# A change to a kernel

A Trainium2 kernel in raw Bass. Each change is traced through the code before it is run; then its result is given, and at the end why.

## The inputs

From the reference program:

~~~python
kernel_name = 'mk_flamingo_gated_d4_seqx_r8_dc3a0c'
~~~

The reference program's inputs, by name, type and shape:

~~~text
x: float32 [8, 128, 128]
ctx_1024: float32 [8, 128, 128]
_lenS2: int32 [8]
mask_BxSxS2_bf0: bool [8, 128, 128]
mask_BxSxS2_ik0: int32 [8, 128, 128]
g_xattn: float32 [4]
g_ffn: float32 [4]
L0_xattn_Wq: float32 [16, 64, 128]
L0_xattn_Wk: float32 [16, 64, 128]
L0_xattn_Wv: float32 [16, 64, 128]
L0_xattn_Wo: float32 [128, 1024]
L0_ffn_w_gate: float32 [512, 128]
L0_ffn_w_up: float32 [512, 128]
L0_ffn_w_down: float32 [128, 512]
L1_xattn_w_q: float32 [128, 128]
L1_xattn_w_k: float32 [128, 128]
L1_xattn_w_v: float32 [128, 128]
L1_xattn_w_o: float32 [128, 128]
L1_xattn_b_o: float32 [128]
L1_ffn_Wg: float32 [128, 8]
L1_ffn_W1: float32 [8, 128, 512]
L1_ffn_b1: float32 [8, 512]
L1_ffn_W2: float32 [8, 512, 128]
L1_ffn_b2: float32 [8, 128]
L2_xattn_W: float32 [128, 128]
L2_xattn_b: float32 [128]
L2_ffn_W_fc: float32 [512, 128]
L2_ffn_ln_w: float32 [512]
L2_ffn_ln_b: float32 [512]
L2_ffn_W_proj: float32 [128, 512]
L3_xattn_w_q: float32 [128, 128]
L3_xattn_b_q: float32 [128]
L3_xattn_w_k: float32 [128, 128]
L3_xattn_b_k: float32 [128]
L3_xattn_w_v: float32 [128, 128]
L3_xattn_b_v: float32 [128]
L3_xattn_w_o: float32 [128, 128]
L3_xattn_b_o: float32 [128]
L3_ffn_norm1_w: float32 [128]
L3_ffn_w1: float32 [512, 128]
L3_ffn_act_scale: float32 [1]
L3_ffn_act_bias: float32 [1]
L3_ffn_norm2_w: float32 [512]
L3_ffn_w2: float32 [128, 512]
~~~

## The kernel

This version passes the check below. Parts that the changes do not touch are left out, as marked.

~~~python
from contextlib import ExitStack
import concourse.bass as bass
from concourse import mybir
F32 = mybir.dt.float32
BF16 = mybir.dt.bfloat16
I32 = mybir.dt.int32
U8 = mybir.dt.uint8
U32 = mybir.dt.uint32
ALU = mybir.AluOpType
ACT = mybir.ActivationFunctionType
AX = mybir.AxisListType
P = 128
B = 8
N = B * P
H = 16
DK0 = 64
DK = P // H
GH = 4
G = H // GH
VW = DK + 1
VW0 = DK0 + 1
F = 512
FT = F // P
NE = 8
# ... lines 25 to 27 left out
SP_ = -(-CAP // SC)
SLOT = SC * SP_
REGION = N
NEG = -1e30
MAGIC = 1.5 * 2 ** 23
# ... lines 33 to 44 left out
TERNARY = ["gateT", "upT", "downT", "fcT", "projT", "w1T", "w2T"]
class Item:
    def __init__(self, b, rep):
        self.b, self.rep, self.k = b, rep, rep % 2
    def back(self, n):
        return Item(self.b - n, self.rep - n) if self.rep - n >= 0 else None
class Event:
    def __init__(self, sem, per, base):
        self.sem, self.per, self.base = sem, per, base
# ... lines 54 to 66 left out
def walk(eng, plan, stages, before={}, after={}, run=lambda layer, fn, it, *args: fn(it, *args)):
    def stage(layer, s, loop, lag, fn, *args):
        rep = s - lag
# ... lines 70 to 75 left out
    def slot(layer, s, entries, loop=None):
# ... lines 77 to 82 left out
    def single(layer, s, loop=None):
# ... lines 84 to 106 left out
EXPERT_BUFS = 5
A0, F0, A1, ROUTE, MOE, A2, F2, A3, F3 = range(9)
LAG = [3, 2, 3, 2, 3, 3, 3, 3, 3]
KIND = ["att", "ffn", "att", "route", "moe", "att_2", "ffn_2", "att", "ffn"]
SIDE = [0, 1, 0, 1, None, 2, 3, 0, 1]
# ... lines 112 to 114 left out
def build(nc, packs, rows_d, mask0_d, mask1_d, lens_d, experts_d, xrows_d, yrows_d, out_d):
    with ExitStack() as ctx:
        def sb(name, shape, dt=F32):
            return ctx.enter_context(nc.sbuf_tensor(name, shape, dt))
        def sem(name):
            return ctx.enter_context(nc.semaphore(name))
# ... lines 121 to 129 left out
        col = {}
        packed = []
        for n, pack in enumerate(PACKS):
# ... lines 133 to 135 left out
            for name, w in pack.items():
                col[name] = tile[:, at:at + w]
                at += w
        x_sb = col["x"].rearrange("p (b d) -> p b d", b=B)
        ctxT = col["ctxT"].rearrange("p (b t) -> p b t", b=B)
        ctx_tok = col["ctx"].rearrange("p (b d) -> p b d", b=B)
        ident = col["ident"]
        ones = col["ones"]
# ... lines 144 to 146 left out
        tanh_g = sb("tanh_g", [P, 8])
# ... lines 148 to 167 left out
        qz = sb("qz", [P, 2, F])
# ... lines 169 to 189 left out
        hid_f2, hT_f2 = qT[:, :, 0:F], qT[:, :, F:2 * F]
        prob = sb("prob", [P, 2, F])
        probT = sb("probT", [P, 2, F])
# ... lines 193 to 197 left out
        minus_magic = sb("minus_magic", [P, 1])[:, 0:1]
        xm = sb("xm", [P, 2, P])
        xqT = sb("xqT", [P, 2, P], BF16)
        qs = sb("qs", [P, 2, 8])
        hs = sb("hs", [P, 2, 8])
        hid = sb("hid", [P, 2, F])
        hid2 = sb("hid2", [P, 2, F])
        sg = sb("sg", [P, 2, F])
        hqT = sb("hqT", [P, 2, F], BF16)
        tern = {n: sb(f"t_{n}", [P, F], F32 if n in ("fcT", "projT") else BF16) for n in TERNARY}
        tmp_t = sb("tmp_t", [P, 2, F])
        asum = sb("asum", [P, len(TERNARY)])
        wmean = sb("wmean", [P, len(TERNARY)])
        winv = sb("winv", [P, len(TERNARY)])
        projw = sb("projw", [P, F])
# ... lines 213 to 226 left out
        k4 = {A1: moe_rows[:, :].rearrange("p (n f) -> p n f", f=F), A3: kz[:, :, :].rearrange("p k (n f) -> p (k n) f", f=F)}
        K4_BUFS = {A1: NE * SC * P // F, A3: B}
# ... lines 229 to 232 left out
        hT = kz[:, :, :].rearrange("p k (t n) -> p k t n", t=FT)[:, :, :, 0:SLOT]
        bank = [ctx.enter_context(nc.psum_tensor(f"bank{i}", [P, 512], F32)) for i in range(8)]
        S_BANK, T_BANK, O_BANK, R_BANK = (0, 1), (2, 3), (4, 5), (6, 7)
        KV_BANK = (T_BANK + O_BANK, S_BANK + T_BANK)
# ... lines 237 to 239 left out
        lens_loaded, kv_loaded = sem("lens_loaded"), sem("kv_loaded")
        ctx_loaded = [sem(f"ctx_loaded{n}") for n in range(2)]
        expert_loaded = [sem(f"expert_loaded{e}") for e in range(NE)]
        rows_clear, rows_zeroed = sem("rows_clear"), sem("rows_zeroed")
        scattered = sem("scattered")
        x_loaded = [sem(f"x_loaded{e}") for e in range(NE)]
        y_stored = [sem(f"y_stored{k}") for k in range(2)]
        y_fetched = [sem(f"y_fetched{b}") for b in range(B)]
        stored = sem("stored")
        pool_const = sem("pool_const")
        tern_dve = sem("tern_dve")
        kv_pe = sem("kv_pe")
# ... lines 252 to 257 stand in the diff
        fold_dve = sem("fold_dve")
        fold_pe = sem("fold_pe")
        crow_clear = sem("crow_clear")
        route_dve = sem("route_dve")
        route_act = sem("route_act")
        att = dict(ln=3, rs=2, xt=1, xt_sb=1, scores=G, shifted=2 * G, probs=G, probsT=G, probsT_sb=G, pv=G, y=1, resid=1)
        ffn = dict(ln=3, rs=2, xt=1, xt_sb=1, ht=1, ht_sb=1, y=1, resid=1)
        E = {
            A0: events(A0, **att, kps=2, k_sb=2, qps=2, q_sb=2, vps=2, v_sb=2, norm=2 * G, ot=2, ot_sb=2),
            F0: events(F0, **ffn, gate=1, up=1, tanh=1, gate_sb=1, up_sb=1, quant=5, hid=7),
            A1: events(A1, **att, q=1, q_sb=G, k4=1, norm=2, ot=1, ot_sb=1),
            ROUTE: events(ROUTE, ln=3, rs=2, xt=1, xt_sb=1, logits=1, lg=4, before=1, places=1, row=2),
            MOE: events(MOE, xt=1, xt_sb=1, h=FT, gelu=FT, y=1, yt_sb=1, yb=1, y_sb=2),
            A2: events(A2, sum=2, ln=3, rs=2, xt=1, xt_sb=1, scores=1, shift=2, probs=1, probsT=1, probsT_sb=1, pv=1,
                       norm=2, ot=1, ot_sb=1, y=1, resid=1),
            F2: events(F2, **ffn, up=1, gelu=1, hid=3, rs_hid=2),
            A3: events(A3, **att, q=1, q_sb=G, k4=1, norm=2, ot=1, ot_sb=1),
            F3: events(F3, **ffn, quant=8, rq=2, up=1, relu=1, squared=1, biased=1, sumsq=1, hw=1, rh=2, hq=7),
        }
        emptied = {
# ... lines 278 to 282 left out
            (F0, "xt"): ("xt_sb", 1), (F0, "gate"): ("gate_sb", 1), (F0, "up"): ("up_sb", 1), (F0, "ht"): ("ht_sb", 1),
            (F0, "y"): ("resid", 1),
            (F3, "xt"): ("xt_sb", 1), (F3, "up"): ("relu", 1), (F3, "ht"): ("ht_sb", 1), (F3, "y"): ("resid", 1),
            (F2, "xt"): ("xt_sb", 1), (F2, "up"): ("gelu", 1), (F2, "ht"): ("ht_sb", 1), (F2, "y"): ("resid", 1),
# ... lines 287 to 299 left out
        for t in range(FT):
            emptied[MOE, f"h{t}"] = ("gelu", t + 1)
        def wait(eng, layer, name, item, j=None):
            if item is not None:
                ev = E[layer][name]
                eng.wait_ge(ev.sem, ev.at(item, j))
        def bank_of_xt(layer):
            return S_BANK[0] if layer == A2 else R_BANK[0]
        def mine_of(layer):
            return slice(P, 2 * P) if layer == A2 else slice(0, P)
        bank_of_up = {F0: T_BANK[1], F2: T_BANK[1], F3: T_BANK[1]}
        bank_of_ht = {F0: T_BANK[1], F2: T_BANK[0], F3: T_BANK[0]}
# ... lines 312 to 314 left out
        def _(sp):
            end = sum(PACK_FIRST.values()) - 4 * P
            x_at, ctx_at = end - 2 * N, end - N
            def load_first(lo, hi, done):
                sp.dma_start(packed[0][:, lo:hi], packs[0][:, lo:hi]).then_inc(done, 16)
            load_first(0, x_at + 2 * P, loaded[0])
            load_first(ctx_at, ctx_at + 2 * P, ctx_loaded[0])
            def load_att0(n):
                part = slice(H * DK0 * n, H * DK0 * n + H * DK0)
                sp.dma_start(packed[1][:, part], packs[1][:, part]).then_inc(att0_loaded[n], 16)
# ... lines 325 to 370 left out
        def _(pool):
# ... lines 372 to 378 left out
            pool.tensor_copy(identb[:, :], ident).then_inc(pool_const, 1)
# ... lines 380 to 382 left out
            def masks():
                pool.wait_ge(loaded[2], 16)
                pool.tensor_copy(utrib[:, :], col["utri"]).then_inc(pool_const, 1)
                pool.wait_ge(mask1_loaded, 16)
                pool.tensor_scalar(neg1[:, :, :], mask1_i32[:, :, :], 0.0, NEG, ALU.is_equal, ALU.mult).then_inc(pool_const, 1)
# ... lines 388 to 390 left out
                pool.tensor_scalar(qneg[:, :], lens_f[:, :], col["piota"], NEG, ALU.is_le, ALU.mult).then_inc(pool_const, 1)
                pool.wait_ge(pool_const, 7)
                for b in range(B):
                    pool.tensor_scalar(neg2[:, b, :], col["kiota"], lens_f[:, b:b + 1], qneg[:, b:b + 1], ALU.is_ge,
                                       ALU.mult).then_inc(pool_const, 1)
            def inverse_root(it, layer, name, out, src, scale, eps):
                ev = E[layer][name]
                pool.tensor_scalar(out, src, scale, eps, ALU.mult, ALU.add).then_inc(ev.sem, 1)
                pool.wait_ge(ev.sem, ev.at(it, 1))
                pool.tensor_tensor(out, out, minus_half, ALU.pow).then_inc(ev.sem, 1)
            def rs(it, layer):
                wait(pool, layer, "ln", it, 2)
                inverse_root(it, layer, "rs", rstd[SIDE[layer]][:, it.k, 0:1], mv[SIDE[layer]][:, it.k, 1:2], 1.0, LN_EPS)
            def rs_hid(it):
# ... lines 405 to 413 stand in the diff
            def mask_keys(it, layer, kT):
                if it.rep == 0:
                    pool.wait_ge(kv_act, 2 if layer == A1 else 6)
                    if layer == A1:
                        pool.wait_ge(rows_zeroed, 48)
                    else:
                        wait(pool, MOE, "y", Item(NE - 1, NE - 1))
                n = K4_BUFS[layer]
                wait(pool, layer, "scores", it.back(n))
                pool.tensor_tensor(k4[layer][:, it.b % n, :].rearrange("p (h t) -> p h t", h=GH),
                                   kT[:, bass.ds(it.b, 1), :].to_broadcast([P, GH, P]),
                                   col["hmask"].rearrange("p (h a) -> p h a", a=1).to_broadcast([P, GH, P]),
                                   ALU.mult).then_inc(E[layer]["k4"].sem, 1)
# ... lines 427 to 446 left out
            stages = {
# ... lines 448 to 454 left out
                F3: [[None, None, None],
                     [(0, rs, F3), (0, rms, 'quant', 1, qs, P, 'rq'), None],
                     [None, None, None],
                     [(1, weigh), (1, rms, 'sumsq', 1, hs, F, 'rh'), None]],
# ... lines 459 to 461 left out
        def _(act):
            def evac(dst, src, layer, name, **kw):
                act.activation(dst, src, ACT.Identity if kw else ACT.Copy, **kw).then_inc(E[layer][name].sem, 1)
            def xt_sb(it, layer):
                wait(act, layer, "xt", it)
                evac(xnT[SIDE[layer]][:, it.k, :], bank[bank_of_xt(layer)][:, 0:P], layer, "xt_sb")
            def exps(it, layer, g):
                wait(act, layer, "shifted", it, 2 * g + 2)
                act.activation(prob[:, g % 2, :], prob[:, g % 2, :], ACT.Exp,
                               scale=float(DK0 if layer == A0 else DK) ** -0.5).then_inc(E[layer]["probs"].sem, 1)
            def probsT_sb(it, layer, g):
                wait(act, layer, "probsT", it, g + 1)
                evac(probT[:, g % 2, :], bank[T_BANK[g % 2]][:, :], layer, "probsT_sb")
            def k_sb(it, c):
                wait(act, A0, "kps", it, c + 1)
                evac(kz[:, it.k, 512 * c:512 * c + 512], bank[R_BANK[AT0[f"k{c}"]]][:, :], A0, "k_sb")
            def q_sb0(it, c):
                wait(act, A0, "qps", it, c + 1)
                evac(qT[:, it.k, 512 * c:512 * c + 512], bank[R_BANK[AT0[f"q{c}"]]][:, :], A0, "q_sb")
            def q_sb(it, layer):
                wait(act, layer, "q", it)
                for g in range(G):
                    mine = slice(GH * DK * g, GH * DK * g + GH * DK)
                    kw = dict(bias=col["bq_3"][mine]) if layer == A3 else {}
                    evac(qz[mine, it.k, P * g:P * g + P], bank[R_BANK[1]][mine, 0:P], layer, "q_sb", **kw)
            def ot_sb(it, layer):
                wait(act, layer, "ot", it)
                evac(oT[:, it.k, mine_of(layer)], bank[R_BANK[0]][:, 0:P], layer, "ot_sb")
            def exps2(it):
                wait(act, A2, "scores", it)
                wait(act, A2, "shift", it)
                act.activation(prob2[:, it.k, :], bank[S_BANK[1]][:, 0:P], ACT.Exp, bias=mx2[:, it.k, 1:2],
                               scale=float(P) ** -0.5, accum_out=rden2[:, it.k, 1:2]).then_inc(E[A2]["probs"].sem, 1)
            def probsT_sb2(it):
                wait(act, A2, "probsT", it)
                evac(probT2[:, it.k, :], bank[O_BANK[it.k]][:, 0:P], A2, "probsT_sb")
            def xq_sb(it, layer):
# ... lines 499 to 504 stand in the diff
                wait(act, F0, "gate", it)
                wait(act, F0, "quant", it)
                wait(act, F0, "hid", it.back(2))
                act.activation(sg[:, it.k, :], bank[T_BANK[0]][:, :], ACT.Tanh, scale=qs[:, it.k, 3:4]
                               ).then_inc(E[F0]["tanh"].sem, 1)
                evac(hid[:, it.k, :], bank[T_BANK[0]][:, :], F0, "gate_sb", scale=qs[:, it.k, 3:4])
            def up_sb(it):
                wait(act, F0, "up", it)
                wait(act, F0, "ht", it.back(2))
                evac(hid2[:, it.k, :], bank[bank_of_up[F0]][:, :], F0, "up_sb", scale=qs[:, it.k, 4:5])
            def relu3(it):
# ... lines 516 to 534 stand in the diff
                act.activation(hid_f2[:, it.k, :], bank[bank_of_up[F2]][:, :], ACT.Gelu).then_inc(E[F2]["gelu"].sem, 1)
            def hT_sb2(it):
                wait(act, F2, "ht", it)
                evac(hT_f2[:, it.k, :], bank[bank_of_ht[F2]][:, :], F2, "ht_sb")
            def gelu_e(it):
                wait(act, MOE, "y", it.back(2))
                for t in range(FT):
                    wait(act, MOE, "h", it, t + 1)
                    act.activation(hT[:, it.k, t, :], bank[t][:, 0:SLOT], ACT.Gelu_apprx_tanh,
                                   bias=expert[it.b % EXPERT_BUFS][:, F + t:F + t + 1]).then_inc(E[MOE]["gelu"].sem, 1)
            def yt_sb(it):
                if it.rep == 0:
                    act.wait_ge(loaded[4], 16)
                wait(act, MOE, "yb", it.back(2))
                wait(act, MOE, "y", it)
                evac(yT[:, it.k, :], bank[O_BANK[it.k]][:, 0:SLOT], MOE, "yt_sb", bias=col["b2T"][:, it.b:it.b + 1])
            def kv_sb(n, c):
                kT, va = ((kT_1, va_1), (kT_3, va_3))[n]
                kw = dict(bias=col["bk_3"]) if n else {}
                half = slice(4 * (c % 2), 4 * (c % 2) + 4)
                act.wait_ge(kv_pe, 4 * n + c + 1)
                if c < 2:
                    act.activation(kT[:, half, :].rearrange("p b t -> p (b t)"), bank[KV_BANK[n][c]][:, :],
                                   ACT.Identity if kw else ACT.Copy, **kw).then_inc(kv_act, 1)
# ... lines 559 to 564 left out
            def prepare():
                act.wait_ge(loaded[0], 16)
                act.activation(tanh_g[:, :], col["gates"], ACT.Tanh).then_inc(gates_ready, 1)
# ... lines 568 to 606 left out
        def _(pe):
# ... lines 608 to 611 left out
            def claim(it, layer, piece):
                found = before_in_bank(layer, piece, it.rep)
                if found is None:
                    return
                pl, pp, pb = found
                name, j = emptied[pl, pp]
                if pl != layer:
                    wait(pe, pl, name, Item(pb, pb), j)
                    if isinstance(it.b, int):
                        return
                    pl, pp, pb = before_in_bank(layer, piece, it.rep + 2)
                    pb -= 2
                    name, j = emptied[pl, pp]
                    assert pl == layer and E[layer][name].at(Item(pb, pb), j) > 0
                wait(pe, layer, name, Item(it.b + (pb - it.rep), pb), j)
            def bank_of(layer, piece, b):
# ... lines 628 to 630 left out
                if layer in (A0, A1, A3):
                    if piece[0] == "s":
                        return S_BANK[int(piece[1]) % 2]
# ... lines 634 to 638 left out
                if layer == A2:
                    return {"xt": S_BANK[0], "ot": 6, "y": 7, "s": S_BANK[1], "t": O_BANK[k], "pv": O_BANK[k]}[piece]
                if layer == ROUTE:
                    return {"xt": R_BANK[0], "lg": T_BANK[1], "places": R_BANK[0]}[piece]
                return {"xt": R_BANK[0], "gate": T_BANK[0], "up": bank_of_up[layer], "ht": bank_of_ht[layer],
                        "y": bank_of_y[layer]}[piece]
            def xt(it, layer):
                wait(pe, layer, "ln" if layer not in (F0, F3) else "quant", it)
                claim(it, layer, "xt")
                src = xn_all[:, it.b, :] if layer == ROUTE else (xm if layer in (F0, F3) else xn[SIDE[layer]])[:, it.k, :]
                pe.transpose(bank[bank_of_xt(layer)][:, 0:P], src, ident).then_inc(E[layer]["xt"].sem, 1)
            def row_scores0(it, c):
                for a in range(2):
                    claim(it, A0, f"s{2 * c + a}")
# ... lines 653 to 659 left out
                for t in range(4):
                    cols = slice(512 * c + P * t, 512 * c + P * t + P)
                    for a in range(2):
                        rows = slice(64 * a, 64 * a + 64)
                        mm_ = pe.matmul(bank[S_BANK[a]][:, P * t:P * t + P], qT[rows, it.k, cols], kz[rows, it.k, cols],
                                        start=False, stop=(t == 3))
                        if t == 3:
                            mm_.then_inc(E[A0]["scores"].sem, 1)
            def scores(it, layer, g):
                claim(it, layer, f"s{g}")
                out = bank[S_BANK[g % 2]]
# ... lines 671 to 678 left out
                mm_ = pe.matmul(out[:, :], qz[:, it.k, P * g:P * g + P], k4[layer][:, it.b % K4_BUFS[layer], :],
                                start=neg is None, stop=True)
                mm_.then_inc(E[layer]["scores"].sem, 1)
            def probsT(it, layer, g):
# ... lines 683 to 685 left out
                claim(it, layer, f"t{g}")
                for j in range(GH):
                    mm_ = pe.transpose(bank[T_BANK[g % 2]][:, P * j:P * j + P], prob[:, g % 2, P * j:P * j + P], ident)
                mm_.then_inc(E[layer]["probsT"].sem, 1)
            def pv(it, layer, g):
                wait(pe, layer, "probsT_sb", it, g + 1)
                if layer == A0:
# ... lines 693 to 695 left out
                    claim(it, layer, f"pv{g}")
                elif g == 0:
                    claim(it, layer, "pv0")
                for j in range(GH):
                    h = GH * g + j
                    if layer == A0:
                        h = 8 * (g // 2) + 2 * j + g % 2
                        mm_ = pe.matmul(bank[O_BANK[g % 2]][:, VW0 * j:VW0 * j + VW0], probT[:, g % 2, P * j:P * j + P],
                                        va0[:, it.k, h, :], start=True, stop=True)
                    else:
                        va = va_1 if layer == A1 else va_3
                        mm_ = pe.matmul(bank[O_BANK[it.k]][:, VW * h:VW * h + VW], probT[:, g % 2, P * j:P * j + P],
                                        va[:, bass.ds(it.b, 1), h, :], start=True, stop=True)
                mm_.then_inc(E[layer]["pv"].sem, 1)
            def proj0(it, which, c):
# ... lines 711 to 717 left out
                claim(it, A0, piece)
                out = bank[bank_of(A0, piece, it.rep)]
                if which == "v":
                    mm_ = pe.matmul(out[:, :], ctxT[:, it.b, :], col["wvT_0"][:, 512 * c:512 * c + 512], start=True, stop=True)
                else:
                    w = col["wkT_0" if which == "k" else "wqT_0"]
                    for t in range(4):
                        rhs = ctxT[:, bass.ds(it.b, 1), :] if which == "k" else xnT[0][:, it.k:it.k + 1, :]
                        mm_ = pe.matmul(out[:, P * t:P * t + P].rearrange("p (a n) -> p a n", a=1),
                                        w[:, 512 * c + P * t:512 * c + P * t + P], rhs, start=True, stop=True)
                mm_.then_inc(E[A0][which + "ps"].sem, 1)
            def ot0(it, c):
                wait(pe, A0, "norm", it, 4 * c + 4)
                piece = f"ot{c}"
                claim(it, A0, piece)
                out = bank[bank_of(A0, piece, it.rep)]
                for t in range(4):
                    mm_ = pe.transpose(out[:, P * t:P * t + P], o_n[:, it.k, 512 * c + P * t:512 * c + P * t + P], ident)
                mm_.then_inc(E[A0]["ot"].sem, 1)
            def y0(it):
# ... lines 738 to 740 left out
                claim(it, A0, "y")
                out = bank[R_BANK[1]][:, 0:P]
                for t in range(8):
                    mm_ = pe.matmul(out, oT[:, it.k, P * t:P * t + P], col["woT_0"][:, P * t:P * t + P],
                                    start=(t == 0), stop=(t == 7))
                mm_.then_inc(E[A0]["y"].sem, 1)
            def q(it, layer):
                wait(pe, layer, "xt_sb", it)
                claim(it, layer, "q")
                pe.matmul(bank[R_BANK[1]][:, 0:P], col["wqT_1" if layer == A1 else "wqT_3"], xnT[0][:, it.k, :],
                          start=True, stop=True).then_inc(E[layer]["q"].sem, 1)
            def ot(it, layer):
                wait(pe, layer, "norm", it)
                claim(it, layer, "ot")
                pe.transpose(bank[R_BANK[0]][:, 0:P], o_n[:, it.k, mine_of(layer)], ident).then_inc(E[layer]["ot"].sem, 1)
            def y(it, layer):
                n = {A1: 1, A2: 2, A3: 3}[layer]
                claim(it, layer, "y")
                out = bank[R_BANK[1]][:, 0:P]
                pe.matmul(out, ones, col[f"bo_{n}"], start=True, stop=False)
                wait(pe, layer, "ot_sb", it)
                pe.matmul(out, oT[:, it.k, mine_of(layer)], col[f"woT_{n}"], start=False, stop=True).then_inc(E[layer]["y"].sem, 1)
            def scores2(it):
                wait(pe, A2, "xt_sb", it)
                claim(it, A2, "s")
                if it.rep == 0:
                    pe.wait_ge(pool_const, 7 + B)
                out = bank[S_BANK[1]][:, 0:P].rearrange("p (a n) -> p a n", a=1)
                pe.matmul(out, identb[:, :], neg2[:, bass.ds(it.b, 1), :], start=True, stop=False)
                pe.matmul(out, xnT[SIDE[A2]][:, it.k, :], ctxT[:, bass.ds(it.b, 1), :], start=False, stop=True
                          ).then_inc(E[A2]["scores"].sem, 1)
            def probsT2(it):
                wait(pe, A2, "probs", it)
                claim(it, A2, "t")
                pe.transpose(bank[O_BANK[it.k]][:, 0:P], prob2[:, it.k, :], ident).then_inc(E[A2]["probsT"].sem, 1)
            def pv2(it):
                wait(pe, A2, "probsT_sb", it)
                claim(it, A2, "pv")
                pe.matmul(bank[O_BANK[it.k]][:, 0:P].rearrange("p (a n) -> p a n", a=1), probT2[:, it.k, :],
                          ctx_tok[:, bass.ds(it.b, 1), :], start=True, stop=True).then_inc(E[A2]["pv"].sem, 1)
# ... lines 781 to 790 stand in the diff
                    wait(pe, layer, "hid", it)
                claim(it, layer, "ht")
                for t in range(FT):
                    mm_ = pe.transpose(bank[bank_of_ht[layer]][:, P * t:P * t + P], src[:, it.k, P * t:P * t + P], ident)
                mm_.then_inc(E[layer]["ht"].sem, 1)
            def y_ffn(it, layer, w):
                wait(pe, layer, "ht_sb", it)
                claim(it, layer, "y")
                out = bank[bank_of(layer, "y", it.rep)][:, 0:P]
                if layer == F2:
# ... lines 801 to 806 stand in the diff
            def logits(it):
                wait(pe, ROUTE, "xt_sb", it)
                claim(it, ROUTE, "lg")
                pe.matmul(bank[T_BANK[1]][:, 0:NE], xnT[1][:, it.k, :], col["wg"], start=True, stop=True
                          ).then_inc(E[ROUTE]["logits"].sem, 1)
            def xt_e(it):
                pe.wait_ge(x_loaded[it.b], 16)
                claim(it, MOE, "xt")
                for c in range(SC):
                    mm_ = pe.transpose(bank[R_BANK[0]][:, SP_ * c:SP_ * c + SP_], x_in[0:SP_, it.b, P * c:P * c + P],
                                       ident[0:SP_, 0:SP_])
                mm_.then_inc(E[MOE]["xt"].sem, 1)
            def hidden(it, piece):
                t = int(piece[1])
                claim(it, MOE, piece)
# ... lines 822 to 828 left out
            def down(it):
                claim(it, MOE, "y")
                w = expert[it.b % EXPERT_BUFS]
                for t in range(FT):
                    wait(pe, MOE, "gelu", it, t + 1)
                    mm_ = pe.matmul(bank[O_BANK[it.k]][:, 0:SLOT], w[:, F + FT + P * t:F + FT + P * t + P], hT[:, it.k, t, :],
                                    start=(t == 0), stop=(t == FT - 1))
                mm_.then_inc(E[MOE]["y"].sem, 1)
            def y_back(it):
                wait(pe, MOE, "yt_sb", it)
                claim(it, MOE, "yb")
                for c in range(SC):
                    mm_ = pe.transpose(bank[R_BANK[1]][0:SP_, P * c:P * c + P], yT[:, it.k, SP_ * c:SP_ * c + SP_], ident)
                mm_.then_inc(E[MOE]["yb"].sem, 1)
            def kv(n, c):
                first = 4 * (c % 2)
                out = bank[KV_BANK[n][c]]
                if c < 2:
                    mm_ = pe.matmul(out[:, :], col["wkT_3" if n else "wkT_1"],
                                    ctxT[:, first:first + 4, :].rearrange("p b t -> p (b t)"), start=True, stop=True)
                else:
# ... lines 850 to 852 left out
                    for b in range(4):
                        mm_ = pe.matmul(out[:, P * b:P * b + P], ctxT[:, first + b, :], col["wvT_13"][:, P * n:P * n + P],
                                        start=not n, stop=(not n or b == 3))
                mm_.then_inc(kv_pe, 1)
# ... lines 857 to 879 left out
            def places(it):
                claim(it, ROUTE, "places")
# ... lines 882 to 886 left out
            def fold():
                pe.wait_ge(tern_dve, 3 * len(TERNARY))
                wait(pe, MOE, "y_sb", Item(NE - 1, NE - 1))
                for t in range(FT):
                    mm_ = pe.matmul(bank[R_BANK[1]][0:1, 0:P], col["lnb_2"][:, t:t + 1], tern["projT"][:, P * t:P * t + P],
                                    start=(t == 0), stop=(t == FT - 1))
                mm_.then_inc(fold_pe, 1)
# ... lines 894 to 899 left out
            stages = {
# ... lines 901 to 904 left out
                F0: [[(2, y_ffn, F0, tern['downT']), (1, up, F0, 'up', tern['upT'][:, :], xqT)],
                     [],
                     [None, None, (0, xt, F0), (1, ht, F0)],
                     [(0, up, F0, 'gate', tern['gateT'][:, :], xqT), None]],
# ... lines 909 to 918 left out
                F2: [[None, (3, y_ffn, F2, projw)],
                     [None, None, (1, up, F2, 'up', tern['fcT'][:, :], xnT[SIDE[F2]])],
                     [None, None, None, (2, ht, F2)],
# ... lines 922 to 958 left out
            walk(pe, PLAN, stages,
                 before={(MOE, 0): kv3, (A0, 3): weight_sums, (F0, 0): ternary_ready(3), (A2, 0): fold,
                         (F2, 0): lambda: pe.wait_ge(fold_dve, FT + 1)})
        @block.vector
        def _(dve):
            def chain(layer, name, it, start=0):
                ev = E[layer][name]
                count = [start]
                def do(ins, hold=True):
                    ins.then_inc(ev.sem, 1)
                    count[0] += 1
                    yield
                    if hold:
                        dve.wait_ge(ev.sem, ev.at(it, count[0]))
# ... lines 973 to 989 left out
            def ln(it, layer):
                k = it.k
                wait(dve, layer, "rs", it)
                if it.rep >= 2:
                    wait(dve, layer, "xt", it.back(2))
# ... lines 995 to 1000 left out
                yield from do(dve.tensor_scalar(out, xs(it), mv[z][:, k, 0:1], rstd[z][:, k, 0:1], ALU.subtract, ALU.mult),
                   hold=layer in (F0, F3))
            def resid(it, layer):
# ... lines 1004 to 1008 left out
                dve.scalar_tensor_tensor(xs(it), out, tanh_g[:, n:n + 1], xs(it), ALU.mult, ALU.add
                                         ).then_inc(E[layer]["resid"].sem, 1)
            def resid_q(it, layer):
                wait(dve, layer, "y", it)
                scale = hs[:, it.k, 7:8]
                out = bank[bank_of_y[layer]][:, 0:P].rearrange("p (a n) -> p a n", a=1)
                dve.scalar_tensor_tensor(xs(it), out, scale, xs(it), ALU.mult, ALU.add).then_inc(E[layer]["resid"].sem, 1)
            def shifted(it, layer, g):
                src = bank[S_BANK[g % 2]][:, :].rearrange("p (h t) -> p h t", h=GH)
# ... lines 1018 to 1020 left out
                yield from do(dve.tensor_reduce(m, src, AX.X, ALU.max))
                if g >= 2 or it.rep >= 1:
                    wait(dve, layer, "probsT", it, g - 1)
                yield from do(dve.tensor_tensor(prob[:, g % 2, :].rearrange("p (h t) -> p h t", h=GH), src,
                                     m.rearrange("p (h a) -> p h a", a=1).to_broadcast([P, GH, P]), ALU.subtract),
                   hold=False)
            def v_sb(it, c):
# ... lines 1028 to 1030 left out
                wait(dve, A0, "pv", it.back(2), 2 * c + 2)
                dve.tensor_copy(va0[:, it.k, 8 * c:8 * c + 8, 0:DK0], bank[R_BANK[AT0[f"v{c}"]]][:, :].rearrange(
                    "p (h n) -> p h n", h=8)).then_inc(E[A0]["v_sb"].sem, 1)
            def ot_sb0(it, c):
                wait(dve, A0, "ot", it, c + 1)
                if c == 0:
                    wait(dve, A0, "y", it.back(2))
                dve.tensor_copy(oT[:, it.k, 512 * c:512 * c + 512], bank[R_BANK[AT0[f"ot{c}"]]][:, :]).then_inc(E[A0]["ot_sb"].sem, 1)
            def norm0(it, g):
                src = bank[O_BANK[g % 2]][:, 0:GH * VW0].rearrange("p (h n) -> p h n", h=GH)
# ... lines 1041 to 1043 left out
                yield from do(dve.reciprocal(r, src[:, :, DK0:VW0]))
                if g == 0:
                    wait(dve, A0, "ot", it.back(2))
                half = o_n[:, it.k, 512 * (g // 2):512 * (g // 2) + 512].rearrange("p (h a n) -> p h a n", h=GH, a=2)
                yield from do(dve.tensor_tensor(half[:, :, g % 2, :], src[:, :, 0:DK0], r.to_broadcast([P, GH, DK0]), ALU.mult), hold=False)
            def norm(it, layer):
                src = bank[O_BANK[it.k]][:, 0:H * VW].rearrange("p (h n) -> p h n", h=H)
# ... lines 1051 to 1053 left out
                yield from do(dve.reciprocal(r, src[:, :, DK:VW]))
                wait(dve, layer, "ot", it.back(2))
                yield from do(dve.tensor_tensor(o_n[:, it.k, 0:P].rearrange("p (h n) -> p h n", h=H), src[:, :, 0:DK],
                                     r.to_broadcast([P, H, DK]), ALU.mult), hold=False)
            def shift2(it):
                wait(dve, A2, "scores", it)
                wait(dve, A2, "probs", it.back(2))
                do = chain(A2, "shift", it)
                yield from do(dve.tensor_reduce(mx2[:, it.k, 0:1], bank[S_BANK[1]][:, 0:P], AX.X, ALU.max))
                yield from do(dve.tensor_scalar(mx2[:, it.k, 1:2], mx2[:, it.k, 0:1], -float(P) ** -0.5, None, ALU.mult), hold=False)
            def norm2(it):
# ... lines 1065 to 1067 left out
                yield from do(dve.reciprocal(rden2[:, it.k, 0:1], rden2[:, it.k, 1:2]))
                wait(dve, A2, "ot", it.back(2))
                yield from do(dve.tensor_scalar(o_n[:, it.k, P:2 * P], bank[O_BANK[it.k]][:, 0:P], rden2[:, it.k, 0:1], None, ALU.mult),
                   hold=False)
            def quant0(it):
# ... lines 1073 to 1076 left out
                wait(dve, F0, "up_sb", it.back(2))
                yield from do(dve.tensor_reduce(qs[:, k, 0:1], xn[1][:, k, :], AX.X, ALU.max, apply_absolute_value=True))
                yield from do(dve.tensor_scalar(qs[:, k, 1:2], qs[:, k, 0:1], 1e-5, 1.0 / 127.0, ALU.max, ALU.mult))
                yield from do(dve.reciprocal(qs[:, k, 2:3], qs[:, k, 1:2]))
                yield from do(dve.tensor_scalar(qs[:, k, 3:5], wmean[:, 0:2], qs[:, k, 1:2], None, ALU.mult))
                wait(dve, F0, "xt", it.back(2))
                yield from do(dve.tensor_scalar(xm[:, k, :], xn[1][:, k, :], qs[:, k, 2:3], MAGIC, ALU.mult, ALU.add))
            def hid0(it):
                k = it.k
                wait(dve, F0, "up_sb", it)
                do = chain(F0, "hid", it)
                yield from do(dve.scalar_tensor_tensor(hid[:, k, :], sg[:, k, :], 1.0, hid[:, k, :], ALU.add, ALU.mult))
                yield from do(dve.tensor_tensor(hid[:, k, :], hid[:, k, :], hid2[:, k, :], ALU.mult))
                yield from do(dve.tensor_reduce(hs[:, k, 0:1], hid[:, k, :], AX.X, ALU.max, apply_absolute_value=True))
                yield from do(dve.tensor_scalar(hs[:, k, 1:2], hs[:, k, 0:1], 1e-5, 1.0 / 127.0, ALU.max, ALU.mult))
                yield from do(dve.reciprocal(hs[:, k, 2:3], hs[:, k, 1:2]))
                yield from do(dve.tensor_scalar(hs[:, k, 7:8], hs[:, k, 1:2], wmean[:, 2:3], tanh_g[:, 4:5], ALU.mult, ALU.mult))
                yield from do(dve.tensor_scalar(hid2[:, k, :], hid[:, k, :], hs[:, k, 2:3], MAGIC, ALU.mult, ALU.add))
            def rms_quant(do, v, wm, xw):
                yield from do(dve.tensor_scalar(v[:, 5:6], v[:, 1:2], v[:, 4:5], 1e-5, ALU.mult, ALU.max))
                yield from do(dve.reciprocal(v[:, 6:7], v[:, 5:6]))
                yield from do(dve.tensor_scalar(v[:, 6:7], v[:, 6:7], v[:, 4:5], 127.0, ALU.mult, ALU.mult))
                yield from do(dve.tensor_scalar(v[:, 3:4], v[:, 5:6], wm, 1.0 / 127.0, ALU.mult, ALU.mult))
                yield from do(dve.tensor_scalar(xw, xw, v[:, 6:7], MAGIC, ALU.mult, ALU.add))
            def quant3(it):
                k = it.k
                do = chain(F3, "quant", it)
                wait(dve, F3, "xt", it.back(2))
                wait(dve, F3, "relu", it.back(2))
                yield from do(dve.tensor_tensor_reduce(xm[:, k, :], xn[1][:, k, :], xn[1][:, k, :], 1.0, 0.0, ALU.mult, ALU.add, qs[:, k, 0:1]))
                yield from do(dve.tensor_tensor(xm[:, k, :], xn[1][:, k, :], col["nw1"], ALU.mult))
                yield from do(dve.tensor_reduce(qs[:, k, 1:2], xm[:, k, :], AX.X, ALU.max, apply_absolute_value=True))
            def scale3(it):
                do = chain(F3, "quant", it, 3)
                k = it.k
                wait(dve, F3, "rq", it)
                yield from rms_quant(do, qs[:, k, :], wmean[:, 5:6], xm[:, k, :])
# ... lines 1114 to 1120 stand in the diff
                yield from do(dve.tensor_reduce(hs[:, k, 1:2], hid2[:, k, :], AX.X, ALU.max, apply_absolute_value=True))
                wait(dve, F3, "rh", it)
                yield from rms_quant(do, hs[:, k, :], wmean[:, 6:7], hid2[:, k, :])
                yield from do(dve.tensor_scalar(hs[:, k, 7:8], hs[:, k, 3:4], tanh_g[:, 7:8], None, ALU.mult))
            def hid2_stats(it):
                k = it.k
                wait(dve, F2, "gelu", it)
                do = chain(F2, "hid", it)
                yield from do(dve.bn_stats(stats_h[:, k, :], hid_f2[:, k, :]))
                yield from do(dve.bn_aggr(mv_h[:, k, :], stats_h[:, k, :]), hold=False)
            def hid2_ln(it):
                k = it.k
                do = chain(F2, "hid", it, 2)
                wait(dve, F2, "rs_hid", it)
                yield from do(dve.tensor_scalar(hid_f2[:, k, :], hid_f2[:, k, :], mv_h[:, k, 0:1], rstd[SIDE[F2]][:, k, 1:2], ALU.subtract, ALU.mult),
                   hold=False)
            def choose(it):
# ... lines 1138 to 1140 left out
                src = bank[T_BANK[1]][:, 0:NE]
                yield from do(dve.max(top[:, b, :], src))
                yield from do(dve.max_index(topi[:, b, :], top[:, b, :], src))
                eiota = col["eiota"].rearrange("p (k e) -> p k e", k=1).to_broadcast([P, TOPK, NE])
                yield from do(dve.tensor_tensor(oh[:, b, :, :], eiota, topi[:, b, 0:TOPK].rearrange("p (k a) -> p k a", a=1
                                                ).to_broadcast([P, TOPK, NE]), ALU.is_equal))
                yield from do(dve.tensor_tensor(chosen[:, b, :], oh[:, b, 0, :], oh[:, b, 1, :], ALU.add))
                if b == 0:
                    dve.tensor_scalar(before_b[:, 0, :], col["eiota"], float(REGION // P), None, ALU.mult
                                      ).then_inc(E[ROUTE]["before"].sem, 1)
                if b + 1 < B:
                    wait(dve, ROUTE, "before", it)
                    dve.tensor_tensor(before_b[:, b + 1, :], before_b[:, b, :], chosen[:, b, :], ALU.add
                                      ).then_inc(E[ROUTE]["before"].sem, 1)
            def row_numbers(it):
# ... lines 1156 to 1158 left out
                yield from do(dve.tensor_tensor(oh[:, it.b, :, :], oh[:, it.b, :, :], got, ALU.mult))
                yield from do(dve.tensor_reduce(row_of[:, it.b, :], oh[:, it.b, :, :], AX.X, ALU.max), hold=False)
            def weigh_experts():
                first = top[:, :, 0:1].to_broadcast([P, B, TOPK])
                rt.do(dve.tensor_tensor(w_tok[:, :, :], top[:, :, 0:TOPK], first, ALU.subtract), hold=False)
                for k in range(2):
                    rt.do(dve.memset(y_out[:, k, P * (SC - 1):P * SC], 0.0), hold=False)
            def share_experts():
                dve.wait_ge(route_act, 1)
                rt.do(dve.tensor_reduce(gsum[:, :], w_tok[:, :, :], AX.X, ALU.add))
                rt.do(dve.reciprocal(gsum[:, :], gsum[:, :]))
                rt.do(dve.tensor_tensor(w_tok[:, :, :], w_tok[:, :, :], gsum[:, :].rearrange("p (b k) -> p b k", k=1
                                        ).to_broadcast([P, B, TOPK]), ALU.mult))
                rt.do(dve.tensor_scalar(w_tok[:, :, :], w_tok[:, :, :], tanh_g[:, 5:6], None, ALU.mult))
            def xeT_sb(it):
                wait(dve, MOE, "xt", it)
                wait(dve, MOE, "h", it.back(2))
                dve.tensor_copy(xeT[:, it.k, :], bank[R_BANK[0]][:, 0:SLOT]).then_inc(E[MOE]["xt_sb"].sem, 1)
            def y_sb(it):
# ... lines 1178 to 1180 left out
                for rows, part in ((SP_, slice(0, P * (SC - 1))), (CAP - SP_ * (SC - 1), slice(P * (SC - 1), P * SC))):
                    dve.tensor_copy(y_out[0:rows, it.k, part], bank[R_BANK[1]][0:rows, part]).then_inc(E[MOE]["y_sb"].sem, 1)
            def moe_sum(it):
                dve.wait_ge(y_fetched[it.b], 16 * TOPK)
                do = chain(A2, "sum", it)
                for j in range(TOPK):
                    yield from do(dve.scalar_tensor_tensor(x_sb[:, it.b, :], y_got[:, it.b, j, :], w_tok[:, it.b, j:j + 1],
                                                           x_sb[:, it.b, :], ALU.mult, ALU.add))
# ... lines 1189 to 1191 left out
            class Count:
                def __init__(self, s):
                    self.s, self.n = s, 0
                def do(self, ins, hold=True):
                    ins.then_inc(self.s, 1)
                    self.n += 1
                    if hold:
                        dve.wait_ge(self.s, self.n)
            rt = Count(route_dve)
            sums, ternary = Count(wsum_dve), Count(tern_dve)
            def weights(it):
                for n in {1: range(0, 4), 2: range(4, 7)}.get(it.rep, ()):
                    dve.wait_ge(loaded[3], 16)
                    sums.do(dve.tensor_reduce(asum[:, n:n + 1], col[TERNARY[n]], AX.X, ALU.add, apply_absolute_value=True),
                            hold=False)
                    yield
                for n in {3: range(0, 3), 4: [3], 5: [4], 6: [5], 7: [6]}.get(it.rep, ()):
                    t = tmp_t[:, n % 2, :]
                    ternary.do(dve.tensor_scalar(t, col[TERNARY[n]], winv[:, n:n + 1], -1.0, ALU.mult, ALU.max), hold=False)
                    yield
                    dve.wait_ge(tern_dve, ternary.n)
                    ternary.do(dve.tensor_scalar(t, t, 1.0, MAGIC, ALU.min, ALU.add), hold=False)
                    yield
                    dve.wait_ge(tern_dve, ternary.n)
                    ternary.do(dve.tensor_scalar(tern[TERNARY[n]][:, :], t, MAGIC, None, ALU.subtract), hold=False)
                    yield
            def neg_mask(it):
                if it.rep == 0:
                    dve.wait_ge(mask0_loaded, 16)
                    dve.scalar_tensor_tensor(neg0[:, :, :], mask0_u8[:, :, :], NEG,
                                             col["causal"].rearrange("p (a t) -> p a t", a=1).to_broadcast([P, B, P]),
                                             ALU.mult, ALU.min).then_inc(prep_dve, 1)
            def means():
                dve.wait_ge(wsum_pe, 1)
                sums.do(dve.tensor_scalar(wmean[:, :], bank[R_BANK[0]][:, 0:len(TERNARY)], 1.0 / (P * F), None, ALU.mult))
                sums.do(dve.tensor_scalar(wmean[:, 0:3], wmean[:, 0:3], 1e-5, None, ALU.max), hold=False)
                sums.do(dve.tensor_scalar(wmean[:, 3:5], wmean[:, 3:5], 1e-6, None, ALU.add), hold=False)
                sums.do(dve.tensor_scalar(wmean[:, 5:7], wmean[:, 5:7], 1e-5, None, ALU.max))
                sums.do(dve.reciprocal(winv[:, :], wmean[:, :]))
                sums.do(dve.tensor_scalar(wmean[:, 0:1], wmean[:, 0:1], 0.5, None, ALU.mult))
                assert sums.n == RED_DONE
            def fold():
                fd = Count(fold_dve)
                dve.wait_ge(tern_dve, 3 * len(TERNARY))
                for t in range(FT):
# ... lines 1237 to 1241 left out
            def prepare():
                dve.memset(minus_magic, -MAGIC).then_inc(prep_dve, 1)
# ... lines 1244 to 1283 left out
def kernel(**inputs):
# ... lines 1285 to 1289 left out
    part = np.arange(P)
# ... lines 1291 to 1300 left out
    cols = dict(
# ... lines 1302 to 1304 left out
        ident=np.eye(P, dtype=f), ones=np.ones((P, P), f),
# ... lines 1306 to 1313 left out
        act_sb=everywhere(np.concatenate([a["L3_ffn_act_scale"], a["L3_ffn_act_bias"]])),
# ... lines 1315 to 1340 left out
~~~

## The check

Each version is built for the chip and then run in the instruction-level simulator with its race detector on. The run must end, and the outputs must be finite and agree with the reference within bounds. A version can fail by a data race, a semaphore race, a deadlock, NaN or inf, wrong values, a read of memory that it has not written, or a refusal by the build. The simulator fills memory that was never written with NaN and refuses most reads of bytes that still belong to an earlier tile.

## Change 1, to the kernel above

~~~diff
--- before.py
+++ after.py
@@ -252,6 +252,9 @@
         kv_act = sem("kv_act")
         prep_dve = sem("prep_dve")
         gates_ready = sem("gates_ready")
+        half_dve, half_pe = sem("half_dve"), sem("half_pe")
+        HALF = slice(0, F // 2), slice(F // 2, F)
+        HALF_SUM, HALF_QUANT, HALF_COPIED = 7, 12, 14
         cleared = sem("cleared")
         wsum_dve = sem("wsum_dve")
         wsum_pe = sem("wsum_pe")
@@ -405,9 +408,14 @@
                 wait(pool, F2, "hid", it, 2)
                 inverse_root(it, F2, "rs_hid", rstd[SIDE[F2]][:, it.k, 1:2], mv_h[:, it.k, 1:2], 1.0, LN_EPS)
             def rms(it, src, j, v, n, name):
-                wait(pool, F3, src, it, j)
+                if name == "rh" and it.rep == B - 1:
+                    pool.wait_ge(half_dve, HALF_SUM)
+                else:
+                    wait(pool, F3, src, it, j)
                 inverse_root(it, F3, name, v[:, it.k, 4:5], v[:, it.k, 0:1], 1.0 / n, 1e-8)
             def weigh(it):
+                if it.rep == B - 1:
+                    return
                 wait(pool, F3, "biased", it)
                 wait(pool, F3, "ht", it.back(2))
                 pool.tensor_tensor(hid2[:, it.k, :], hid[:, it.k, :], col["nw2"], ALU.mult).then_inc(E[F3]["hw"].sem, 1)
@@ -499,6 +507,10 @@
                 wait(act, layer, "xt", it)
                 evac(xqT[:, it.k, :], bank[R_BANK[0]][:, 0:P], layer, "xt_sb", bias=minus_magic)
             def hq_sb(it, layer):
+                if layer == F3 and it.rep == B - 1:
+                    act.wait_ge(half_pe, 2)
+                    evac(hqT[:, it.k, HALF[0]], bank[bank_of_ht[F3]][:, HALF[0]], F3, "ht_sb", bias=minus_magic)
+                    return
                 wait(act, layer, "ht", it)
                 evac(hqT[:, it.k, :], bank[bank_of_ht[layer]][:, :], layer, "ht_sb", bias=minus_magic)
             def half_gate(it):
@@ -516,19 +528,21 @@
                 k = it.k
                 wait(act, F3, "up", it)
                 wait(act, F3, "quant", it)
-                act.activation(sg[:, k, :], bank[bank_of_up[F3]][:, :], ACT.Relu, scale=qs[:, k, 3:4]
+                part = HALF[0] if it.rep == B - 1 else slice(0, F)
+                act.activation(sg[:, k, part], bank[bank_of_up[F3]][:, part], ACT.Relu, scale=qs[:, k, 3:4]
                                ).then_inc(E[F3]["relu"].sem, 1)
                 wait(act, F3, "relu", it)
-                act.activation(sg[:, k, :], sg[:, k, :], ACT.Square).then_inc(E[F3]["squared"].sem, 1)
+                act.activation(sg[:, k, part], sg[:, k, part], ACT.Square).then_inc(E[F3]["squared"].sem, 1)
             def hid3(it):
                 k = it.k
                 wait(act, F3, "hw", it.back(2))
                 wait(act, F3, "squared", it)
-                act.activation(hid[:, k, :], sg[:, k, :], ACT.Identity, bias=col["act_sb"][:, 1:2],
+                part = HALF[0] if it.rep == B - 1 else slice(0, F)
+                act.activation(hid[:, k, part], sg[:, k, part], ACT.Identity, bias=col["act_sb"][:, 1:2],
                                scale=col["act_sb"][:, 0:1]).then_inc(E[F3]["biased"].sem, 1)
                 wait(act, F3, "rh", it.back(2))
                 wait(act, F3, "biased", it)
-                act.activation(sg[:, k, :], hid[:, k, :], ACT.Square, accum_out=hs[:, k, 0:1]
+                act.activation(sg[:, k, part], hid[:, k, part], ACT.Square, accum_out=hs[:, k, 0:1]
                                ).then_inc(E[F3]["sumsq"].sem, 1)
             def gelu2(it):
                 wait(act, F2, "up", it)
@@ -781,10 +795,24 @@
             def up(it, layer, piece, w, lhs):
                 wait(pe, layer, "xt_sb", it)
                 claim(it, layer, piece)
+                if layer == F3 and it.rep == B - 1:
+                    pe.matmul(bank[S_BANK[1]][:, HALF[1]], lhs[:, it.k, :], w[:, HALF[1]], start=True, stop=True
+                              ).then_inc(half_pe, 1)
+                    pe.matmul(bank[bank_of_up[F3]][:, HALF[0]], lhs[:, it.k, :], w[:, HALF[0]], start=True, stop=True
+                              ).then_inc(E[F3]["up"].sem, 1)
+                    return
                 pe.matmul(bank[bank_of(layer, piece, it.rep)][:, :], lhs[:, it.k, :], w, start=True, stop=True
                           ).then_inc(E[layer][piece].sem, 1)
             def ht(it, layer):
                 src = hid2 if layer != F2 else hid_f2
+                if layer == F3 and it.rep == B - 1:
+                    claim(it, F3, "ht")
+                    for n, out in enumerate((bank[bank_of_ht[F3]], bank[S_BANK[0]])):
+                        pe.wait_ge(half_dve, HALF_QUANT + n)
+                        for t in (2 * n, 2 * n + 1):
+                            mm_ = pe.transpose(out[:, P * t:P * t + P], hid2[:, it.k, P * t:P * t + P], ident)
+                        mm_.then_inc(half_pe, 1)
+                    return
                 if layer == F3:
                     wait(pe, layer, "hq", it)
                 else:
@@ -801,6 +829,8 @@
                     pe.matmul(out, ones, crow[:, :], start=True, stop=False)
                 src = hT_f2 if layer == F2 else hqT
                 for t in range(FT):
+                    if layer == F3 and it.rep == B - 1 and t == FT // 2:
+                        pe.wait_ge(half_dve, HALF_COPIED)
                     mm_ = pe.matmul(out, src[:, it.k, P * t:P * t + P], w[:, P * t:P * t + P],
                                     start=(t == 0 and layer != F2), stop=(t == FT - 1))
                 mm_.then_inc(E[layer]["y"].sem, 1)
@@ -1114,7 +1144,46 @@
             def ln_quant(it, layer):
                 yield from ln(it, layer)
                 yield from (quant0 if layer == F0 else quant3)(it)
+            def hq3_halves(it):
+                k, (lo, hi) = it.k, HALF
+                v, count = hs[:, k, :], [0]
+                def do(ins, hold=True):
+                    ins.then_inc(half_dve, 1)
+                    count[0] += 1
+                    yield
+                    if hold:
+                        dve.wait_ge(half_dve, count[0])
+                dve.wait_ge(half_pe, 1)
+                yield from do(dve.tensor_scalar(sg[:, k, hi], bank[S_BANK[1]][:, hi], qs[:, k, 3:4], 0.0, ALU.mult, ALU.max))
+                yield from do(dve.tensor_tensor(sg[:, k, hi], sg[:, k, hi], sg[:, k, hi], ALU.mult))
+                yield from do(dve.tensor_scalar(hid[:, k, hi], sg[:, k, hi], col["act_sb"][:, 0:1], col["act_sb"][:, 1:2],
+                                                ALU.mult, ALU.add))
+                yield from do(dve.tensor_tensor_reduce(sg[:, k, hi], hid[:, k, hi], hid[:, k, hi], 1.0, 0.0, ALU.mult, ALU.add,
+                                                       v[:, 2:3]))
+                wait(dve, F3, "ht", it.back(2))
+                yield from do(dve.tensor_tensor(hid2[:, k, hi], hid[:, k, hi], col["nw2"][:, hi], ALU.mult))
+                wait(dve, F3, "biased", it)
+                yield from do(dve.tensor_tensor(hid2[:, k, lo], hid[:, k, lo], col["nw2"][:, lo], ALU.mult))
+                wait(dve, F3, "sumsq", it)
+                yield from do(dve.tensor_tensor(v[:, 0:1], v[:, 0:1], v[:, 2:3], ALU.add))
+                assert count[0] == HALF_SUM
+                yield from do(dve.tensor_reduce(v[:, 1:2], hid2[:, k, :], AX.X, ALU.max, apply_absolute_value=True))
+                wait(dve, F3, "rh", it)
+                yield from do(dve.tensor_scalar(v[:, 5:6], v[:, 1:2], v[:, 4:5], 1e-5, ALU.mult, ALU.max))
+                yield from do(dve.reciprocal(v[:, 6:7], v[:, 5:6]))
+                yield from do(dve.tensor_scalar(v[:, 6:7], v[:, 6:7], v[:, 4:5], 127.0, ALU.mult, ALU.mult))
+                yield from do(dve.tensor_scalar(hid2[:, k, lo], hid2[:, k, lo], v[:, 6:7], MAGIC, ALU.mult, ALU.add), hold=False)
+                assert count[0] == HALF_QUANT
+                yield from do(dve.tensor_scalar(hid2[:, k, hi], hid2[:, k, hi], v[:, 6:7], MAGIC, ALU.mult, ALU.add), hold=False)
+                dve.wait_ge(half_pe, 3)
+                yield from do(dve.tensor_scalar(hqT[:, k, hi], bank[S_BANK[0]][:, hi], -MAGIC, None, ALU.add), hold=False)
+                assert count[0] == HALF_COPIED
+                yield from do(dve.tensor_scalar(v[:, 3:4], v[:, 5:6], wmean[:, 6:7], 1.0 / 127.0, ALU.mult, ALU.mult))
+                yield from do(dve.tensor_scalar(v[:, 7:8], v[:, 3:4], tanh_g[:, 7:8], None, ALU.mult))
             def hq3(it):
+                if it.rep == B - 1:
+                    yield from hq3_halves(it)
+                    return
                 k = it.k
                 do = chain(F3, "hq", it)
                 wait(dve, F3, "hw", it)
~~~

### Trace

1. Hunks in order.
 - Semaphores `half_dve`, `half_pe`; `HALF` = columns 0:256 and 256:512; constants 7, 12, 14.
 - Pool: `rms` for `rh` of item 7 waits `half_dve` >= 7; `weigh` returns at item 7.
 - ACT: `hq_sb` at item 7 waits `half_pe` >= 2 and copies the low half of T_BANK[0], bank 2, into `hqT`; `relu3` and `hid3` work on the low half.
 - PE: `up` splits into S_BANK[1] (bank 1) high and T_BANK[1] (bank 3) low; `ht` splits into bank 2 low and S_BANK[0] (bank 0) high; `y_ffn` waits `half_dve` >= 14 before t = 2.
 - DVE: `hq3_halves` replaces `hq3` for item 7, with `k` = 1.

2. Are the constants right? Counting increments of `half_dve`: relu 1, square 2, affine 3, sum of squares 4, high weighting 5, low weighting 6, add 7. `HALF_SUM` = 7 holds. Max 8, clamp 9, reciprocal 10, factor 11, low quantise 12: `HALF_QUANT` = 12. High quantise 13, high copy 14: `HALF_COPIED` = 14, then 15 and 16 for the scales. `half_pe`: high matmul 1, low transposes 2, high transposes 3. The waits 1, 2 and 3 match. Each semaphore has one incrementing engine. VectorE is strict FIFO, and the Trainium skill (TensorE) states that matmuls start and complete in program order, so no wait here can be met by an increment out of order.

3. Which increments vanish? `hw`, `hq` and `ht` of item 7 are not posted. The `hw` readers are `hq3` (diverted) and `hid3` through `it.back(2)`, whose largest item is 5. The `hq` wait sits in the diverted `ht`. `ht` is awaited by `hq_sb` (diverted) and by `back(2)`, again at most item 5. `up`, `ht_sb`, `relu`, `squared`, `biased`, `sumsq`, `rh` and `y` are still posted. The `emptied` entry for `ht` names `ht_sb`, and `hq_sb` still posts it once. F3 is the last layer, so no later base in a shared count needs the lost ones among the printed lines.

4. Banks 0 and 1 are taken without a `claim`. Is A3 still in them? A3 item 7 writes scores for g = 2 into bank 0 and for g = 3 into bank 1, and DVE `shifted` reads them. Then follow `probs`, `probsT`, `pv`, `norm`, `ot`, `y`, `resid` of A3 item 7, then `ln` and `quant` of F3 item 7, `xt`, `xt_sb`, and only then `up`, by `wait(pe, layer, "xt_sb", it)`. That chain orders every A3 reader before the high matmul. Bank 0 is later still, behind `half_dve` >= 13. A2 finished with its use of them before A3's items.

5. Do two engines meet in one bank? Bank 1: PE writes, DVE reads after `half_pe` >= 1, and PE moves to bank 3. Bank 3: ACT reads after `up`. Bank 2: PE writes two transposes, ACT reads after `half_pe` >= 2 while PE writes bank 0. Bank 0: DVE reads after `half_pe` >= 3. Splitting into separate banks is what keeps ACT and DVE apart. `bank_of_y` is in left-out lines; whether F3's y bank coincides with one of these is not shown. By the time y(7) is issued, the low part has passed `ht_sb`; the previous y(6) is read by `resid_q`, and its bank cannot be checked here.

6. First reads of SBUF. `sg[:, 1, hi]` is written by op 1 before ops 2 and 3. `hid[:, 1, hi]` by op 3. `hid2` high by op 5; low by op 6 from ACT's `hid` low after `biased`(7). `v[:, 2:3]` is op 4's accumulator. `v[:, 0:1]` is ACT's low sum, awaited through `sumsq`, and op 7 adds the two. Pool reads it after 7, and DVE reads `v[:, 4:5]` after `rh`(7). No unwritten byte is read.

7. Overwrites of item 5 in slot 1. `hid` high: readers were Pool `weigh`(5) and ACT Square(5). DVE ran `hq3`(5) earlier and waited there on `hw`(5) and on `rh`(5), and Pool's `rh`(5) waits `sumsq`(5). So both readers, and the Square's write into `sg`, are ordered before op 1. `hid2`: `wait(dve, F3, "ht", it.back(2))` stands before ops 5 and 6. `hqT` high: reader y(5) on PE precedes `ht`(7) in PE's order, and DVE waits `half_pe` >= 3. The low half behaves as ACT's earlier copy did. ACT and DVE write disjoint columns in `sg`, `hid` and `hqT`.

8. Same-engine hazards inside the sequence: the Trainium skill (VectorE) warns that the pipeline flush does not make a read-after-write safe. Ops 1 to 11 all hold, including the `v` columns. Op 12 does not hold, and op 13 touches the other half. Op 14 reads PSUM after PE consumed op 13. Ops 15 and 16 hold, so `v[:, 7:8]` is complete before `resid_q` uses it as a scalar.

9. Operands. Op 1 has one PSUM tensor input and an SBUF `[P, 1]` scalar. Op 14 reads PSUM fp32 and writes bf16 SBUF. The other new tensor operations have both inputs in SBUF at partition 0. `tensor_tensor_reduce` has the argument form of `quant3`. Matmul outputs are 256 columns in one bank. Legal for their engines.

10. Values. `max(x * scale, 0)` equals Relu of the scaled input; the square and affine match ACT's. Max is taken over all 512 columns after both weightings. `127 * v4 / v5`, the MAGIC rounding and `-MAGIC` repeat `rms_quant` and the biased copy; the transposed integers fit bf16. The y matmul reads `hqT` low after `ht_sb` and high after 14. The accumulation has one `start` at t = 0.

11. Deadlock: DVE now waits in mid-sequence for PE (`half_pe` >= 3), while `hq3` previously waited on no PE stage after `up`. PE `ht`(7) needs only DVE 12 and 13, both ahead of that wait, so the pair itself has no cycle. A cycle would need PE work ahead of `ht`(7), such as y(6), to wait on a DVE residual placed behind op 14. If y uses one bank, `claim` for y(6) waits on `resid_q`(5). Item 5 is two items older than 7; the F3 PE and DVE stage lists and `walk` are left out, so the relative place cannot be read. `up`(7) was already a predecessor of `hq3`(7), so waiting `half_pe` >= 1 adds nothing new.

12. Does `it.rep == B - 1` pick the same item on every engine? The engines that run `walk` use `rep = s - lag`; whether the plan has loops, with symbolic `b`, is in left-out lines. If item 7 of a lag-0 stage were inside a loop, `rep` might be a representative. The printed lines do not show this for F3, so it remains a risk and not a finding.

13. Weighing: semaphore counts, reuse orders, banks and arithmetic close. The riskiest new access is the unclaimed write to banks 0 and 1, closed by `wait(pe, layer, "xt_sb", it)` behind the A3 residual. The remaining doubt is DVE's mid-sequence wait against the unseen slot order, which would be a hang. The forecast is that the version passes.

Verdict before the run: it passes the check (chance of passing: 77 in 100).

### Result

The version passed the check.

## Why change 1 passed

A near version failed with a data race:

~~~text
PsumBankConflict: PSUM bank conflict (core 0): DVE READ(bank3) and the earlier Activation READ(bank3) both use PSUM bank 3, partitions 0-31, and nothing orders them: the earlier instruction is Activation instruction #525 and engine DVE is only synchronized with Activation instructions through #524.
Prior Instruction I-1714 : ACT Activation wait:S[ffn_quant]>=104 out=[dt.float32@sg_set+512:[[1024, 128], [1, 256]]] in=[dt.float32@bank3_set:[[512, 128], [1, 256]], 0, dt.float32@qs_set+11:[[16, 128], [1, 1]], 0] func=ActivationFunctionType.Relu  update:S[ffn_relu]++1
[cut]
~~~

From that version to this one:

~~~diff
--- before.py
+++ after.py
@@ -509,5 +509,5 @@
             def hq_sb(it, layer):
                 if layer == F3 and it.rep == B - 1:
-                    act.wait_ge(half_pe, 1)
+                    act.wait_ge(half_pe, 2)
                     evac(hqT[:, it.k, HALF[0]], bank[bank_of_ht[F3]][:, HALF[0]], F3, "ht_sb", bias=minus_magic)
                     return
@@ -796,4 +796,10 @@
                 wait(pe, layer, "xt_sb", it)
                 claim(it, layer, piece)
+                if layer == F3 and it.rep == B - 1:
+                    pe.matmul(bank[S_BANK[1]][:, HALF[1]], lhs[:, it.k, :], w[:, HALF[1]], start=True, stop=True
+                              ).then_inc(half_pe, 1)
+                    pe.matmul(bank[bank_of_up[F3]][:, HALF[0]], lhs[:, it.k, :], w[:, HALF[0]], start=True, stop=True
+                              ).then_inc(E[F3]["up"].sem, 1)
+                    return
                 pe.matmul(bank[bank_of(layer, piece, it.rep)][:, :], lhs[:, it.k, :], w, start=True, stop=True
                           ).then_inc(E[layer][piece].sem, 1)
@@ -1148,6 +1154,6 @@
                     if hold:
                         dve.wait_ge(half_dve, count[0])
-                wait(dve, F3, "up", it)
-                yield from do(dve.tensor_scalar(sg[:, k, hi], bank[bank_of_up[F3]][:, hi], qs[:, k, 3:4], 0.0, ALU.mult, ALU.max))
+                dve.wait_ge(half_pe, 1)
+                yield from do(dve.tensor_scalar(sg[:, k, hi], bank[S_BANK[1]][:, hi], qs[:, k, 3:4], 0.0, ALU.mult, ALU.max))
                 yield from do(dve.tensor_tensor(sg[:, k, hi], sg[:, k, hi], sg[:, k, hi], ALU.mult))
                 yield from do(dve.tensor_scalar(hid[:, k, hi], sg[:, k, hi], col["act_sb"][:, 0:1], col["act_sb"][:, 1:2],
@@ -1170,5 +1176,5 @@
                 assert count[0] == HALF_QUANT
                 yield from do(dve.tensor_scalar(hid2[:, k, hi], hid2[:, k, hi], v[:, 6:7], MAGIC, ALU.mult, ALU.add), hold=False)
-                dve.wait_ge(half_pe, 2)
+                dve.wait_ge(half_pe, 3)
                 yield from do(dve.tensor_scalar(hqT[:, k, hi], bank[S_BANK[0]][:, hi], -MAGIC, None, ALU.add), hold=False)
                 assert count[0] == HALF_COPIED
~~~

The easiest place to break is the concurrent ReLU of F3's last item: ACT reads columns 0:256 while DVE reads columns 256:512. Disjoint columns do not make that safe. The Trainium skill's PSUM page gives the deciding rule, which is to guard by bank × quadrant; it records the error even for ScalarE-read with VectorE-read at disjoint columns.

The near version had one full-width `up` matmul into `bank_of_up[F3]`, which is T_BANK[1], bank 3. DVE waited only for `up`, so nothing ordered its read against ACT's Relu read. The message names exactly this: DVE READ(bank3) against the earlier Activation READ(bank3), I-1714, a Relu on 256 columns.

Here the high half goes to `bank[S_BANK[1]][:, HALF[1]]`, bank 1, and DVE waits `half_pe` >= 1 and reads that bank. The low half stays in bank 3, read by ACT after `up`. In the kernel before the change, the full-width Relu on ACT was the printed F3 reader of the `up` output.

Bank 1 is written without a `claim`. `wait(pe, layer, "xt_sb", it)` puts that write behind A3 item 7's residual and so behind its `shifted` reads.

On a chip. No chip run of this version is shown, and a pass in the simulator leaves that open.

The trace in hindsight. The forecast was right. Step 5 decided it: separate banks keep ACT and DVE apart, which is what the near version lacked. The counts recompute: 7, 12 and 14 on `half_dve`, ending at 16, and 1, 2 and 3 on `half_pe`; the missing `hw`, `hq` and `ht` posts of item 7 have no remaining reader in the printed lines.

The pass settles, for the simulator, the open doubts of step 5 (the bank of y), step 11 (the slot order and a hang) and step 12 (`it.rep` inside a loop). Those steps rested on left-out lines and said so. Step 7's order of y(5) before `ht`(7) on PE also rested on the unprinted F3 stage list. So did step 4's sentence that A2 was done with banks 0 and 1 before A3's items: no printed line shows it for all items, and the argument needs only that A2 item 7 comes before F3 item 7's write.

To carry over. When one engine's read of a matmul result is split by columns between ScalarE and VectorE, check that the halves lie in different PSUM banks or that a wait orders the two reads; then check that any borrowed bank's last reader comes before the new write.
